# A change to a kernel

A Trainium2 kernel in raw Bass. Each change is traced through the code before it is run; then its result is given, and at the end why.

## The inputs

From the reference program:

~~~python
kernel_name = 'mk_decoder_postln_d2_seqx_r8_5cd9e2'
~~~

The reference program's inputs, by name, type and shape:

~~~text
x: float32 [32, 64, 128]
ctx_1024: float32 [32, 64, 128]
L0_attn_ln1_g: float32 [128]
L0_attn_ln1_b: float32 [128]
L0_attn_ln2_g: float32 [128]
L0_attn_ln2_b: float32 [128]
L0_attn_W1: float32 [128, 512]
L0_attn_b1: float32 [512]
L0_attn_W2: float32 [512, 128]
L0_attn_b2: float32 [128]
L0_xattn_Wq: float32 [128, 128]
L0_xattn_bq: float32 [128]
L0_xattn_Wk: float32 [128, 128]
L0_xattn_bk: float32 [128]
L0_xattn_Wv: float32 [128, 128]
L0_xattn_bv: float32 [128]
L0_xattn_Wo: float32 [128, 128]
L0_xattn_bo: float32 [128]
L0_ffn_wg: float32 [128, 8]
L0_ffn_w1: float32 [8, 128, 512]
L0_ffn_b1: float32 [8, 512]
L0_ffn_w2: float32 [8, 512, 128]
L0_ffn_b2: float32 [8, 128]
L1_attn_W_write: float32 [128, 128]
L1_attn_W_read: float32 [128, 128]
L1_attn_decay: float32 []
L1_attn_log_alpha: float32 []
L1_xattn_w: float32 [128]
L1_xattn_u: float32 [128]
L1_ffn_attention_mask: float32 [4, 1, 512, 512]
L1_ffn_position_ids: int32 [4, 512]
L1_ffn_router_w: float32 [128, 1]
L1_ffn_router_b: float32 [1]
L1_ffn_wq: float32 [128, 128]
L1_ffn_wk: float32 [128, 128]
L1_ffn_wv: float32 [128, 128]
L1_ffn_wo: float32 [128, 128]
L1_ffn_w1: float32 [128, 512]
L1_ffn_w2: float32 [512, 128]
L1_ffn_ln1: float32 [128]
L1_ffn_ln2: float32 [128]
~~~

## The kernel

This version passes the check below. Parts that the changes do not touch are left out, as marked.

~~~python
from contextlib import ExitStack
import numpy as np
import concourse.bass as bass
from concourse import mybir
F32 = mybir.dt.float32
BF16 = mybir.dt.bfloat16
I32 = mybir.dt.int32
ALU = mybir.AluOpType
ACT = mybir.ActivationFunctionType
AX = mybir.AxisListType.X
B, S, D = 32, 64, 128
T = B * S
P = 128
NT = T // P
NQ = NT // 4
H, HD = 16, 8
F = 512
FC = F // P
E, TOPK = 8, 2
CAP = TOPK * ((T + E - 1) // E)
LN_EPS = 1e-5
RMS_EPS = 1e-6
NEG = -1e30
KEEP = int(0.125 * S)
NSEL = KEEP - 1
BPS = P // KEEP
NS = B // BPS
BT = NT // NS
VW = 2 * (HD + 1)
def constants():
# ... lines 31 to 36 left out
    W = 16
    ok = (k[None] <= pos[:, None]) & (k[None] >= pos[:, None] - (W - 1)) & (k[None] <= 2 * pos[:, None] - (W - 1))
    c["window"] = np.where(ok, 0.0, NEG)
    npad = np.where(pos < W - 1, np.minimum(pos + 1, W - 1 - pos), 0)
# ... lines 41 to 51 left out
    c["row_index"] = np.tile(p[None, :], (P, 1))
    c["decay_steps"] = np.maximum(p[None, :] - 1 - p[:, None], 0)
    c["causal"] = same & (p[None, :] > p[:, None]) & (pos[:, None] > 0)
    c["steps"] = np.tile(np.maximum(k - 1.0, 0.0)[None], (P, 8))
    c["carry"] = np.tile((k > 0)[None], (P, 8))
    c["first_choice"] = np.tile(E - np.arange(E)[None], (P, 1))
    c["expert_base"] = np.tile((CAP * np.arange(E))[None], (P, 1))
# ... lines 59 to 62 left out
    c["inv_freq"] = np.tile((1.0 / np.float32(10000.0) ** (np.arange(0, HD, 2, dtype=np.float32) / np.float32(HD)))[None], (P, 1))
    c["scan_carry"] = np.tile((np.arange(2 * NT) > 0)[None], (P, E))
    at, cols = {}, []
# ... lines 66 to 68 left out
        at[name] = (n, a.shape[1])
# ... lines 70 to 72 left out
CONST_AT, CONST = constants()
def build(nc, io):
    with ExitStack() as ctx:
        def sb(name, shape, dt=F32):
            return ctx.enter_context(nc.sbuf_tensor(name, [P] + shape, dt))
        def sem(name):
            return ctx.enter_context(nc.semaphore(name))
        x_tok = sb("x_tok", [NT, D])
        x_side = sb("x_side", [NT, D])
        work = sb("work", [NT, D])
# ... lines 83 to 87 left out
        v_pair = sb("v_pair", [B, H // 2, VW])
        k_heads = sb("k_heads", [2, 2, 8, S])
        probs = sb("probs", [2, H * S])
        probsT = sb("probsT", [2, H * S])
        neg_max = sb("neg_max", [2, H])
        neg_max0 = sb("neg_max0", [4, H])
        pad_exp = sb("pad_exp", [4, H])
        denom = sb("denom", [2, H])
        r_denom = sb("r_denom", [2, H])
        stats = sb("stats", [NT, 6])
        mv = sb("mv", [NT, 2])
        var_e = sb("var_e", [NT, 1])
        rstd = sb("rstd", [NT, 1])
        neg_half = sb("neg_half", [NT])
        con = sb("con", [CONST.shape[1]])
        ident_bf = sb("ident_bf", [P], BF16)
# ... lines 104 to 137 left out
        ROUTE = {"onehot": 0, "logits": 256, "eq": 384, "gate": 512, "tot": 640, "run": 896, "at": 1152, "m0": 1408,
                 "m1": 1424, "c": 1440, "e": 1456, "gt": 1472, "tie": 1488, "ge": 1504}
        place = sb("place", [2, TOPK * NT], I32)
        expert_in = nc.dram_tensor("expert_in", (E * CAP + TOPK * T, D), F32, kind="Internal").ap()
        expert_out = nc.dram_tensor("expert_out", (E * CAP, D), F32, kind="Internal").ap()
        def expert_x(e):
            return q_diag[:, 2 * e:2 * e + 2].rearrange("p t g n -> p (t g) n")
        def expert_y(e):
            return probsT[:, e % 2, 0:512].rearrange("p (t d) -> p t d", d=D)
        def fetched(k, t):
            return x_side[:, t] if k == 0 else k_comp[:, t].rearrange("p g s -> p (g s)")
        def route(name, n):
            return routing[:, ROUTE[name]:ROUTE[name] + n]
        def sel(t):
            return mw1[:, t // 4, (t % 4) * P:(t % 4 + 1) * P]
        def selT(t):
            return mw1[:, 4 + t // 4, (t % 4) * P:(t % 4 + 1) * P]
        def rope_z(g, which, half):
            at = 3072 + g * 512 + which * 256 + half * P
            return hT_flat[:, at:at + P]
        def scrap(i):
            return probsT[:, :, :].rearrange("p a n -> p (a n)")[:, i * P:(i + 1) * P]
        def seqs(ap):
            return ap.rearrange("p (b s) -> p b s", s=S)
        def rec_b(q, i):
            return hT[:, q % 2, i]
        def con_at(name):
            a, n = CONST_AT[name]
            return con[:, a:a + n]
        ident = con_at("ident")
        COL = {"bq": 0, "bk": 2, "b1": 4, "u": 8, "w": 9, "ln1": 10, "ln2": 11, "router": 12, "decay": 13,
               "log_alpha": 14, "router_b": 15, "half_alpha": 16, "log_gamma": 17, "ed": 18, "eg": 19, "t": 20, "t2": 21, "t3": 22}
        def col(name, n=1):
            return cols[:, COL[name]:COL[name] + n]
        bank = ctx.enter_context(nc.psum_tensor("bank", [P, 8, 512], F32))
# ... lines 173 to 184 left out
        def names(stage, *what):
            return {n: sem(f"{stage}_{n}") for n in what}
        class Chain:
            def __init__(self, eng, s):
                self.eng, self.s, self.n = eng, s, 0
            def __call__(self, ins):
                self.n += 1
                ins.then_inc(self.s, 1)
                self.eng.wait_ge(self.s, self.n)
        def end_stage(eng, n):
            eng.drain().then_inc(stage_end, 1)
            eng.wait_ge(stage_end, 4 * n)
        ATT = ("spread", "scores", "shifted", "exp", "transposed", "evacuated", "weighted", "taken", "max", "pad")
        att = {s: names(s, *(ATT if s == "cross" else ATT[:-2])) for s in ("self", "cross", "slots")}
        LNS = ("stats", "rstd", "y", "yT", "yT_out")
        norm_sems = names("norm", *LNS)
        ln = {s: {**norm_sems, "tiles": NT * i, "quads": NQ * i}
              for i, s in enumerate(("ln1", "ln3", "ln4", "ln5", "ln6", "ln7", "ln8"))}
        ln["ln2"] = {**names("norm2", "stats", "rstd"), "tiles": 0, "quads": 0}
        s_h, s_hT, s_o, s_o_free, s_h_free = (sem(n) for n in ("ffn_h", "ffn_hT", "ffn_out", "ffn_out_free", "ffn_h_free"))
        s_mh, s_mhT, s_mo, s_mo_free, s_mh_free = (sem(n) for n in ("moe_h", "moe_hT", "moe_out", "moe_out_free", "moe_h_free"))
        s_side = sem("s_side")
        s_qkv, s_qv_free, s_k_free = sem("s_qkv"), sem("s_qv_free"), sem("s_k_free")
        s_oT, s_oTs, s_wo, s_wo_free = sem("s_oT"), sem("s_oTs"), sem("s_wo"), sem("s_wo_free")
        s_r = names("route", "logits", "chosen", "ranks", "gap", "exp", "slots")
        s_moe = names("experts", "zeroed", "placed", "turned", "xT", "out")
        s_moe_in = [sem(f"moe_in{e}") for e in range(E)]
# ... lines 212 to 217 left out
        block = ctx.enter_context(nc.Block())
        def head_view(ap):
            return ap.rearrange("p (h k) -> p h k", k=S)
        o_view = bank[:, 6, 0:H * (HD + 1)].rearrange("p (h e) -> p h e", e=HD + 1)
        def att_spread(pool, s, n):
            hm = con_at("head_of_row")[:, None, :, None].to_broadcast([P, 2, 8, S])
            for i in range(n):
                if i >= 2:
                    pool.wait_ge(s["scores"], i - 1)
                nc.gpsimd.tensor_tensor(k_heads[:, i % 2], k_comp[:, i, :, None, :].to_broadcast([P, 2, 8, S]),
                                        hm, ALU.mult).then_inc(s["spread"], 1)
        def att_pe(pe, s, n, mask_lhs, mask_of):
            def scores(i):
                pe.wait_ge(s["spread"], i + 1)
                if i >= 2:
                    pe.wait_ge(s["shifted"], i - 1)
                for g in (0, 1):
                    out = bank[:, 2 * (i % 2) + g, :]
                    nc.tensor.matmul(out, q_diag[:, i, g], k_heads[:, i % 2, g].rearrange("p h k -> p (h k)"),
                                     start=True, stop=False)
                    last = nc.tensor.matmul(out, mask_lhs, mask_of(i), start=False, stop=True)
                last.then_inc(s["scores"], 1)
            def turn(i):
                pe.wait_ge(s["exp"], i + 1)
                if i >= 1:
                    pe.wait_ge(s["evacuated"], i)
                for hp in range(H // 2):
                    last = nc.tensor.transpose(bank[:, 4 + hp // 4, (hp % 4) * P:(hp % 4 + 1) * P],
                                               probs[:, i % 2, hp * P:(hp + 1) * P], ident)
                last.then_inc(s["transposed"], 1)
            def weigh(i):
                pe.wait_ge(s["evacuated"], i + 1)
                if i >= 1:
                    pe.wait_ge(s["taken"], i)
                for b in (0, 1):
                    for hp in range(H // 2):
                        at = hp * P + b * S
                        last = nc.tensor.matmul(bank[b * S:(b + 1) * S, 6, hp * VW:(hp + 1) * VW],
                                                probsT[:, i % 2, at:at + S], v_pair[:, 2 * i + b, hp],
                                                start=True, stop=True)
                last.then_inc(s["weighted"], 1)
            for i in range(n + 2):
                if i < n:
                    scores(i)
                if 1 <= i <= n:
                    turn(i - 1)
                if i >= 2:
                    weigh(i - 2)
        def att_act(act, s, n, pad):
            def evac(i):
                act.wait_ge(s["transposed"], i + 1)
                if i >= 2:
                    act.wait_ge(s["weighted"], i - 1)
                nc.scalar.copy(probsT[:, i % 2], bank[:, 4:6, :].rearrange("p a n -> p (a n)")).then_inc(s["evacuated"], 1)
            for i in range(n):
                if i >= 1:
                    evac(i - 1)
                if pad:
                    act.wait_ge(s["max"], i + 1)
                    if i >= 4:
                        act.wait_ge(s["taken"], i - 3)
                    nc.scalar.activation(pad_exp[:, i % 4], neg_max0[:, i % 4], ACT.Exp).then_inc(s["pad"], 1)
                act.wait_ge(s["shifted"], i + 1)
                nc.scalar.activation(probs[:, i % 2], probs[:, i % 2], ACT.Exp).then_inc(s["exp"], 1)
            evac(n - 1)
        def att_dve(dve, s, n, pad, link):
            def shift(i):
                m = neg_max[:, i % 2]
                sc = bank[:, 2 * (i % 2):2 * (i % 2) + 2, :].rearrange("p a (h k) -> p (a h) k", k=S)
                dve.wait_ge(s["scores"], i + 1)
                link(nc.vector.tensor_reduce(m, sc, AX, ALU.max, negate=True))
                if pad:
                    link(nc.vector.tensor_scalar(m, m, con_at("pad_ceiling"), None, ALU.min))
                    if i >= 4:
                        dve.wait_ge(s["pad"], i - 3)
                    nc.vector.tensor_scalar(neg_max0[:, i % 4], m, 0.0, None, ALU.min).then_inc(s["max"], 1)
                if i >= 2:
                    dve.wait_ge(s["transposed"], i - 1)
                nc.vector.tensor_tensor(head_view(probs[:, i % 2]), sc, m[:, :, None].to_broadcast([P, H, S]),
                                        ALU.add).then_inc(s["shifted"], 1)
            def take(i):
                d, r = denom[:, i % 2], r_denom[:, i % 2]
                dve.wait_ge(s["weighted"], i + 1)
                if pad:
                    dve.wait_ge(s["pad"], i + 1)
                    link(nc.vector.scalar_tensor_tensor(d, pad_exp[:, i % 4], con_at("npad"), o_view[:, :, HD],
                                                        ALU.mult, ALU.add))
                    link(nc.vector.reciprocal(r, d))
                else:
                    link(nc.vector.reciprocal(r, o_view[:, :, HD]))
                nc.vector.tensor_tensor(work[:, i].rearrange("p (h d) -> p h d", d=HD), o_view[:, :, 0:HD],
                                        r[:, :, None].to_broadcast([P, H, HD]), ALU.mult).then_inc(s["taken"], 1)
            for i in range(n + 2):
                if i < n:
                    shift(i)
                if i >= 2:
                    take(i - 2)
        def ln_stats(s, t):
            def f(link):
                link(nc.vector.bn_stats(stats[:, t], work[:, t]))
                nc.vector.bn_aggr(mv[:, t], stats[:, t]).then_inc(s["stats"], 1)
            return f
        def ln_apply(dve, s, t, out):
            dve.wait_ge(s["rstd"], s["tiles"] + t + 1)
            return nc.vector.tensor_scalar(out, work[:, t], mv[:, t, 0:1], rstd[:, t], ALU.subtract, ALU.mult)
        def ln_dve(dve, s, link, head, tail, lag=2):
            for t in range(NT + lag):
                if t < NT:
                    head(t)
                    ln_stats(s, t)(link)
                if t >= lag:
                    tail(t - lag)
        def rstd_of(pool, s, t, link, eps=LN_EPS):
            pool.wait_ge(s["stats"], s["tiles"] + t + 1)
            link(nc.gpsimd.tensor_scalar(var_e[:, t], mv[:, t, 1:2], eps, None, ALU.add))
            nc.gpsimd.tensor_tensor(rstd[:, t], var_e[:, t], neg_half[:, t:t + 1], ALU.pow).then_inc(s["rstd"], 1)
        def ln_pool(pool, s, link, eps=LN_EPS):
            for t in range(NT):
                rstd_of(pool, s, t, link, eps)
        def ln_pe(pe, s, quad, src):
            bk = 6 + quad % 2
            if s["quads"] + quad >= 2:
                pe.wait_ge(s["yT_out"], s["quads"] + quad - 1)
            for j in range(4):
                t = 4 * quad + j
                pe.wait_ge(s["y"], s["tiles"] + t + 1)
                last = nc.tensor.transpose(bank[:, bk, j * P:(j + 1) * P], src[:, t], ident)
            last.then_inc(s["yT"], 1)
        def ln_act(act, s, quad):
            act.wait_ge(s["yT"], s["quads"] + quad + 1)
            nc.scalar.copy(xT[:, quad * 512:(quad + 1) * 512], bank[:, 6 + quad % 2, :]).then_inc(s["yT_out"], 1)
        LOADS = ((rows[:, :, :], "rows"), (cols[:, 0:16], "cols"), (aw1[:, :], "L0_attn_W1"),
# ... lines 350 to 354 left out
        N_W = len(LOADS)
        @block.sync
        def _(sp):
            sp.dma_start(con[:, :], io["const"]).then_inc(s_con, 16)
            sp.dma_start(k_comp[:, :, :, :], io["k_self"]).then_inc(s_attn_in, 16)
            sp.dma_start(q_diag[:, :, :, :], io["q_self"]).then_inc(s_attn_in, 16)
            sp.dma_start(v_pair[:, :, :, :], io["v_self"]).then_inc(s_attn_in, 16)
            sp.dma_start(x_tok[:, :, :], io["x"]).then_inc(s_x, 16)
            for dst, src in LOADS:
                sp.dma_start(dst, io[src]).then_inc(s_w, 16)
            sp.wait_ge(s_setup, 3)
            sp.dma_start(expert_in[0:E * CAP, :].rearrange("(n p) d -> p n d", p=P),
                         hT[:, 0, 0, None, 0:D].to_broadcast([P, E * CAP // P, D])).then_inc(s_moe["zeroed"], 16)
            sp.wait_ge(s_w, 16 * N_W)
            sp.wait_ge(s_x, 16)
# ... lines 370 to 376 left out
            for q in range(NQ):
                sp.wait_ge(ln["ln8"]["y"], ln["ln8"]["tiles"] + 4 * q + 4)
                sp.dma_start(io["out"][:, 4 * q:4 * q + 4], x_tok[:, 4 * q:4 * q + 4]).then_inc(s_out, 16)
            sp.wait_ge(s_out, 16 * NQ)
            sp.wait_ge(stage_end, 4)
        @block.gpsimd
        def _(pool):
# ... lines 384 to 386 left out
            link(nc.gpsimd.memset(hT[:, 0, 0, 0:D], 0.0))
            nc.gpsimd.memset(xT0[:, 0:1], 0.0).then_inc(s_setup, 1)
            pool.wait_ge(s_con, 16)
            pool.wait_ge(s_attn_in, 48)
            att_spread(pool, att["self"], NT)
            ln_pool(pool, ln["ln1"], link)
            for q in range(NQ):
                side = x_side[:, 4 * q:4 * q + 4]
                pool.wait_ge(ln["ln1"]["yT"], q + 1)
                tt(side, side, rows[:, 4:5].to_broadcast([P, 4, D]), ALU.add).then_inc(s_side, 1)
            for t in range(NT + 2):
                if t < NT:
                    rstd_of(pool, ln["ln2"], t, link)
                if t >= 2:
                    rstd_of(pool, ln["ln3"], t - 2, link)
            for q in range(NQ):
                pool.wait_ge(ln["ln3"]["y"], ln["ln3"]["tiles"] + 4 * q + 4)
                tt(x_side[:, 4 * q:4 * q + 4], x_tok[:, 4 * q:4 * q + 4], rows[:, 6:7].to_broadcast([P, 4, D]),
                   ALU.add).then_inc(s_side, 1)
# ... lines 406 to 409 left out
            for j in range(TOPK * NT):
                nc.gpsimd.indirect_dma_start(
                    out=expert_in[:, :], out_offset=bass.IndirectOffsetOnAxis(ap=place[:, 0, j:j + 1], axis=0),
                    in_=x_tok[:, j % NT], in_offset=None).then_inc(s_moe["placed"], 16)
            pool.wait_ge(s_moe["placed"], 16 * TOPK * NT)
            for b in (0, 1):
                pool.wait_ge(s_moe_st[b], 16 * (E // 2))
            for t in range(NT):
                for k in (0, 1):
                    nc.gpsimd.indirect_dma_start(
                        out=fetched(k, t), out_offset=None, in_=expert_out[:, :],
                        in_offset=bass.IndirectOffsetOnAxis(ap=place[:, 1, k * NT + t:k * NT + t + 1], axis=0))                        .then_inc(s_fetch[t % 4], 16)
                if t >= 2:
                    rstd_of(pool, ln["ln5"], t - 2, link)
            for t in range(NT - 2, NT):
                rstd_of(pool, ln["ln5"], t, link)
            ln_pool(pool, ln["ln6"], link, LN_EPS / 4)
            for q in range(NQ):
                if q >= 2:
                    pool.wait_ge(s_rec["sum"], q - 1)
                pool.wait_ge(s_rec["exp"], q + 1)
                tt(seqs(rec_b(q, 1))[:, :, 2:S], seqs(rec_b(q, 0))[:, :, 1:S - 1],
                   seqs(ctxT[:, q * 512:(q + 1) * 512])[:, :, 1:S - 1], ALU.mult).then_inc(s_rec["ekv"], 1)
                if q >= 1:
                    for t in range(4 * q - 4, 4 * q):
                        rstd_of(pool, ln["ln7"], t, link)
            for t in range(NT - 4, NT):
                rstd_of(pool, ln["ln7"], t, link)
            def rms(n):
                pool.wait_ge(s_slot["squares"], n)
                link(ts(slot_s[:, 2:4], slot_s[:, 0:2], 1.0 / D, RMS_EPS, ALU.mult, ALU.add))
                tt(slot_s[:, 4:6], slot_s[:, 2:4], neg_half[:, 0:2], ALU.pow).then_inc(s_slot["rms"], 1)
            rms(1)
            pool.wait_ge(s_slot["keys"], 1)
# ... lines 444 to 448 left out
        def _(pe):
            mm, tr = nc.tensor.matmul, nc.tensor.transpose
            def cols4(bk, j, n=P):
                return bank[:, bk, j * n:(j + 1) * n]
# ... lines 453 to 456 left out
            att_pe(pe, att["self"], NT, ident_bf[:, :], mb(0))
            pe.wait_ge(att["self"]["taken"], NT)
            pe.wait_ge(s_w, 16 * N_W)
            for q in range(NQ + 1):
# ... lines 461 to 480 left out
            for q in range(NQ):
# ... lines 482 to 487 left out
                for w, src, bk in ((wk, ctxT, b0 + 1), (wq, xT, b0)):
                    if src is xT:
                        pe.wait_ge(ln["ln3"]["yT_out"], ln["ln3"]["quads"] + q + 1)
                    sv = src[:, q * 512:(q + 1) * 512].rearrange("p (t b s) -> p t b s", b=2, s=S)
                    for g in (0, 1):
# ... lines 493 to 501 left out
            pe.wait_ge(s_qv_free, NQ)
            pe.wait_ge(s_k_free, NQ)
            att_pe(pe, att["cross"], NT, ident_bf[:, :], mb(1))
            for q in range(NQ + 3):
                if q < NQ:
                    if q >= 2:
                        pe.wait_ge(s_oTs, q - 1)
                    pe.wait_ge(att["cross"]["taken"], 4 * q + 4)
                    for j in range(4):
                        last = tr(cols4(q % 2, j), work[:, 4 * q + j], ident)
                    last.then_inc(s_oT, 1)
                if 1 <= q <= NQ:
                    u = q - 1
                    pe.wait_ge(s_oTs, u + 1)
                    if u >= 2:
                        pe.wait_ge(s_wo_free, 4 * (u - 1))
                    for j in range(4):
                        mm(cols4(2 + u % 2, j), probsT[:, u % 2, j * P:(j + 1) * P], wo[:, :], start=True, stop=True)\
                            .then_inc(s_wo, 1)
                if q == 2:
                    pe.wait_ge(att["cross"]["taken"], NT)
                if 2 <= q <= NQ + 1:
                    ln_pe(pe, ln["ln4"], q - 2, x_tok)
                if q >= 3:
                    u = q - 3
                    pe.wait_ge(ln["ln4"]["yT_out"], ln["ln4"]["quads"] + u + 1)
                    for t in range(4 * u, 4 * u + 4):
                        last = mm(bank[:, 5, t * E:(t + 1) * E], xT[:, t * P:(t + 1) * P], wg[:, :], start=True, stop=True)
            last.then_inc(s_r["logits"], 1)
            pe.wait_ge(s_r["chosen"], 1)
            oh = route("onehot", 2 * NT * E)
            mm(bank[:, 0, 0:256], con_at("earlier_row"), oh, start=True, stop=True).then_inc(s_r["ranks"], 1)
            mm(bank[:, 1, 0:256], con_at("ones"), oh, start=True, stop=True).then_inc(s_r["ranks"], 1)
            tr(bank[:, 3, 0:P], wcomb[:, P:2 * P], ident).then_inc(s_lin["w"], 1)
            pe.wait_ge(s_lin["w_sb"], 1)
            mm(bank[:, 2, 0:P], wcomb[:, 0:P], wcomb[:, 2 * P:3 * P], start=True, stop=True).then_inc(s_lin["w"], 1)
            pe.wait_ge(s_lin["w_sb"], 2)
            def turn_in(e):
                pe.wait_ge(s_moe_in[e], 16)
                if e >= 2:
                    pe.wait_ge(s_moe["xT"], e - 1)
                for j in range(4):
                    last = tr(cols4(6 + e % 2, j), expert_x(e)[:, j], ident)
                last.then_inc(s_moe["turned"], 1)
            turn_in(0)
            for e in range(E + 1):
                if e < E:
                    pe.wait_ge(s_moe["xT"], e + 1)
                    for f in range(FC):
                        if e >= 1:
                            pe.wait_ge(s_mhT, FC * (e - 1) + f + 1)
                        mm(bank[:, f], mw1[:, e, f * P:(f + 1) * P], probs[:, e % 2, 0:512], start=True, stop=True)                            .then_inc(s_mh, 1)
                if e + 1 < E:
                    turn_in(e + 1)
# ... lines 556 to 700 left out
        def _(act):
# ... lines 702 to 720 left out
                             ACT.Identity, bias=cols[:, COL["bk"] + g:COL["bk"] + g + 1])
                last.then_inc(s_k_free, 1)
            att_act(act, att["cross"], NT, True)
            for q in range(NQ + 2):
                if q < NQ:
                    act.wait_ge(s_oT, q + 1)
                    if q >= 2:
                        act.wait_ge(s_wo, 4 * (q - 1))
                    cp(probsT[:, q % 2, 0:512], bank[:, q % 2]).then_inc(s_oTs, 1)
                if q >= 2:
                    ln_act(act, ln["ln4"], q - 2)
            act.wait_ge(s_r["gap"], 1)
            A(route("e", NT), route("e", NT), ACT.Exp).then_inc(s_r["exp"], 1)
            link(A(col("t"), col("decay"), ACT.Exp, scale=-1.0))
            A(col("t3"), col("log_alpha"), ACT.Exp).then_inc(s_lin["consts"], 1)
            act.wait_ge(s_lin["one_plus"], 1)
            link(A(col("log_gamma"), col("t2"), ACT.Ln))
            link(nc.scalar.mul(col("log_gamma"), col("log_gamma"), -1.0))
            A(decay[:, :], con_at("decay_steps"), ACT.Exp, scale=col("log_gamma")).then_inc(s_lin["consts"], 1)
            act.wait_ge(s_lin["w"], 1)
            cp(wcomb[:, 2 * P:3 * P], bank[:, 3, 0:P]).then_inc(s_lin["w_sb"], 1)
            act.wait_ge(s_lin["w"], 2)
            cp(wcomb[:, 3 * P:4 * P], bank[:, 2, 0:P]).then_inc(s_lin["w_sb"], 1)
            def input_out(e):
                act.wait_ge(s_moe["turned"], e + 1)
                if e >= 2:
                    act.wait_ge(s_mh, FC * (e - 1))
                cp(probs[:, e % 2, 0:512], bank[:, 6 + e % 2]).then_inc(s_moe["xT"], 1)
            input_out(0)
            for e in range(E):
# ... lines 751 to 811 left out
        def _(dve):
# ... lines 813 to 820 left out
            dve.wait_ge(s_w, 16 * N_W)
            s = ln["ln1"]
            def head(t):
                link(tt(work[:, t], work[:, t], x_tok[:, t], ALU.add))
            def tail(t):
                link(ln_apply(dve, s, t, x_side[:, t]))
                link(tt(x_side[:, t], x_side[:, t], rows[:, 0], ALU.mult))
                tt(x_side[:, t], x_side[:, t], rows[:, 1], ALU.add).then_inc(s["y"], 1)
            ln_dve(dve, s, link, head, tail)
            for t in range(NT + 4):
                if t < NT:
                    dve.wait_ge(s_side, t // 4 + 1)
                    dve.wait_ge(s_o, t + 1 if t < 0 else 4 * (t // 4) + 4)
                    x = tt(work[:, t], bank[:, 4 + (t // 4) % 2, (t % 4) * P:(t % 4 + 1) * P], x_side[:, t], ALU.add)
                    x.then_inc(s_o_free, 1)
                    dve.wait_ge(s_o_free, t + 1)
                    ln_stats(ln["ln2"], t)(link)
                if 2 <= t < NT + 2:
                    u = t - 2
                    link(ln_apply(dve, ln["ln2"], u, work[:, u]))
                    link(tt(work[:, u], work[:, u], rows[:, 2], ALU.mult))
                    link(tt(work[:, u], work[:, u], rows[:, 3], ALU.add))
                    link(tt(work[:, u], work[:, u], x_tok[:, u], ALU.add))
                    ln_stats(ln["ln3"], u)(link)
                if t >= 4:
                    ln_apply(dve, ln["ln3"], t - 4, x_tok[:, t - 4]).then_inc(ln["ln3"]["y"], 1)
            for q in range(NQ):
                b0 = 3 * (q % 2)
                dve.wait_ge(s_qkv, q + 1)
# ... lines 850 to 862 left out
            def head(t):
                dve.wait_ge(s_wo, 4 * (t // 4) + 4)
                dve.wait_ge(s_side, NQ + t // 4 + 1)
                tt(work[:, t], bank[:, 2 + (t // 4) % 2, (t % 4) * P:(t % 4 + 1) * P], x_side[:, t], ALU.add).then_inc(s_wo_free, 1)
                dve.wait_ge(s_wo_free, t + 1)
            def tail(t):
                ln_apply(dve, ln["ln4"], t, x_tok[:, t]).then_inc(ln["ln4"]["y"], 1)
            ln_dve(dve, s, link, head, tail)
            def v3(name):
                return route(name, NT * E).rearrange("p (t e) -> p t e", e=E)
            def over_e(ap):
                return ap[:, :, None].to_broadcast([P, NT, E])
# ... lines 875 to 879 left out
            for k in (0, 1):
# ... lines 881 to 889 left out
                else:
                    last.then_inc(s_r["chosen"], 1)
            tt(route("e", NT), route("m1", NT), route("m0", NT), ALU.subtract).then_inc(s_r["gap"], 1)
            dve.wait_ge(s_r["exp"], 1)
            link(ts(route("m0", NT), route("e", NT), 1.0, None, ALU.add))
# ... lines 895 to 923 left out
            for e in range(E):
# ... lines 925 to 927 left out
                tt(expert_y(e), bank[:, 4 + e % 2].rearrange("p (t d) -> p t d", d=D),
                   mb2[:, e:e + 1].to_broadcast([P, 4, D]), ALU.add).then_inc(s_moe["out"], 1)
            def head(t):
                dve.wait_ge(s_fetch[t % 4], 32 * (t // 4 + 1))
                link(stt(work[:, t], fetched(0, t), route("m0", NT)[:, t:t + 1], x_tok[:, t], ALU.mult, ALU.add))
                link(stt(work[:, t], fetched(1, t), route("m1", NT)[:, t:t + 1], work[:, t], ALU.mult, ALU.add))
            def tail(t):
                ln_apply(dve, s, t, x_tok[:, t]).then_inc(s["y"], 1)
            ln_dve(dve, s, link, head, tail)
            s = ln["ln6"]
            for q in range(NQ + 2):
                if q < NQ:
                    dve.wait_ge(s_lin["scores"], q + 1)
                    if q >= 2:
                        dve.wait_ge(s_lin["read"], 4 * (q - 1))
                    tt(probs[:, q % 2, 0:512].rearrange("p (t n) -> p t n", n=P), bank[:, q % 2].rearrange("p (t n) -> p t n", n=P),
                       decay[:, None, :].to_broadcast([P, 4, P]), ALU.mult).then_inc(s_lin["masked"], 1)
                if 1 <= q <= NQ:
                    for t in range(4 * q - 4, 4 * q):
                        dve.wait_ge(s_lin["read"], 4 * q)
                        stt(work[:, t], bank[:, 4 + (q - 1) % 2, (t % 4) * P:(t % 4 + 1) * P], col("half_alpha"), x_tok[:, t],
                            ALU.mult, ALU.add).then_inc(s_lin["taken"], 1)
                        dve.wait_ge(s_lin["taken"], t + 1)
                        ln_stats(s, t)(link)
                if q >= 2:
                    for t in range(4 * q - 8, 4 * q - 4):
                        ln_apply(dve, s, t, x_tok[:, t]).then_inc(s["y"], 1)
            s = ln["ln7"]
            for j in (0, 1):
# ... lines 957 to 1014 left out
            def squares_of(src):
                for g in range(NS):
                    last = stt(scrap(g + 4 * (src is slot_x)), src[:, g], 1.0, src[:, g], ALU.mult, ALU.mult,
                               accum_out=slot_s[:, g:g + 1])
                last.then_inc(s_slot["squares"], 1)
            def scaled(src, n):
                dve.wait_ge(s_slot["rms"], n)
                for g in range(NS):
                    last = ts(hT_flat[:, g * P:(g + 1) * P], src[:, g], slot_s[:, 4 + g:5 + g], None, ALU.mult)
                last.then_inc(s_slot["hn"], 1)
# ... lines 1025 to 1074 left out
            s = ln["ln8"]
            def head(t):
                dve.wait_ge(s_sel["back"], t // 4 + 1)
                link(stt(work[:, t], x_tok[:, t], ge[:, t:t + 1], bank[:, 4 + t // 4, (t % 4) * P:(t % 4 + 1) * P], ALU.mult, ALU.add))
            def tail(t):
                ln_apply(dve, s, t, x_tok[:, t]).then_inc(s["y"], 1)
            ln_dve(dve, s, link, head, tail)
            end_stage(dve, 1)
def lay_out(i):
# ... lines 1084 to 1099 left out
    a["rows"] = np.tile(np.stack([f(n) for n in ("L0_attn_ln1_g", "L0_attn_ln1_b", "L0_attn_ln2_g", "L0_attn_ln2_b",
                                                 "L0_attn_b2", "L0_xattn_bv", "L0_xattn_bo", "L0_xattn_bo")])[None], (P, 1, 1))
    one = lambda n: np.broadcast_to(f(n).reshape(1, 1), (P, 1))
    two = lambda n: np.tile(f(n).reshape(2, 64).T, (2, 1))
# ... lines 1104 to 1115 left out
    a["mb2"] = np.tile(f("L0_ffn_b2")[None], (P, 1, 1))
# ... lines 1117 to 1129 left out
def kernel(**inputs):
    import concourse.bacc as bacc
    from concourse.bass_utils import run_bass_kernel_spmd
    nc = bacc.Bacc("TRN2", target_bir_lowering=False, num_devices=1)
    arrays = {f"in_{n}": v for n, v in lay_out(inputs).items()}
    io = {n[3:]: nc.dram_tensor(n, v.shape, mybir.dt.from_np(v.dtype), kind="ExternalInput").ap() for n, v in arrays.items()}
    io["out"] = nc.dram_tensor("out", (P, NT, D), F32, kind="ExternalOutput").ap()
    build(nc, io)
    r = run_bass_kernel_spmd(nc, [arrays], core_ids=[0])
    return np.ascontiguousarray(np.asarray(r.results[0]["out"]).transpose(1, 0, 2)).reshape(B, S, D)
~~~

## The check

Each version is built for the chip and then run in the instruction-level simulator with its race detector on. The run must end, and the outputs must be finite and agree with the reference within bounds. A version can fail by a data race, a semaphore race, a deadlock, NaN or inf, wrong values, a read of memory that it has not written, or a refusal by the build. The simulator fills memory that was never written with NaN and refuses most reads of bytes that still belong to an earlier tile.

## Change 1, to the kernel above

~~~diff
--- before.py
+++ after.py
@@ -90,14 +90,15 @@
         probs = sb("probs", [2, H * S])
         probsT = sb("probsT", [2, H * S])
         neg_max = sb("neg_max", [2, H])
+        neg_cap = sb("neg_cap", [2, H])
         neg_max0 = sb("neg_max0", [4, H])
         pad_exp = sb("pad_exp", [4, H])
         denom = sb("denom", [2, H])
         r_denom = sb("r_denom", [2, H])
         stats = sb("stats", [NT, 6])
         mv = sb("mv", [NT, 2])
-        var_e = sb("var_e", [NT, 1])
-        rstd = sb("rstd", [NT, 1])
+        var_e = sb("var_e", [NT])
+        rstd = sb("rstd", [NT])
         neg_half = sb("neg_half", [NT])
         con = sb("con", [CONST.shape[1]])
         ident_bf = sb("ident_bf", [P], BF16)
@@ -187,10 +188,14 @@
         class Chain:
             def __init__(self, eng, s):
                 self.eng, self.s, self.n = eng, s, 0
-            def __call__(self, ins):
+            def mark(self, ins):
                 self.n += 1
                 ins.then_inc(self.s, 1)
-                self.eng.wait_ge(self.s, self.n)
+                return self.n
+            def wait(self, n):
+                self.eng.wait_ge(self.s, n)
+            def __call__(self, ins):
+                self.wait(self.mark(ins))
         def end_stage(eng, n):
             eng.drain().then_inc(stage_end, 1)
             eng.wait_ge(stage_end, 4 * n)
@@ -205,7 +210,7 @@
         s_mh, s_mhT, s_mo, s_mo_free, s_mh_free = (sem(n) for n in ("moe_h", "moe_hT", "moe_out", "moe_out_free", "moe_h_free"))
         s_side = sem("s_side")
         s_qkv, s_qv_free, s_k_free = sem("s_qkv"), sem("s_qv_free"), sem("s_k_free")
-        s_oT, s_oTs, s_wo, s_wo_free = sem("s_oT"), sem("s_oTs"), sem("s_wo"), sem("s_wo_free")
+        s_oT, s_oTs, s_wo = sem("s_oT"), sem("s_oTs"), sem("s_wo")
         s_r = names("route", "logits", "chosen", "ranks", "gap", "exp", "slots")
         s_moe = names("experts", "zeroed", "placed", "turned", "xT", "out")
         s_moe_in = [sem(f"moe_in{e}") for e in range(E)]
@@ -218,7 +223,8 @@
         block = ctx.enter_context(nc.Block())
         def head_view(ap):
             return ap.rearrange("p (h k) -> p h k", k=S)
-        o_view = bank[:, 6, 0:H * (HD + 1)].rearrange("p (h e) -> p h e", e=HD + 1)
+        def o_view(i):
+            return bank[:, 6 + i % 2, 0:H * VW].rearrange("p (a b h e) -> p a b h e", b=2, h=2, e=HD + 1)
         def att_spread(pool, s, n):
             hm = con_at("head_of_row")[:, None, :, None].to_broadcast([P, 2, 8, S])
             for i in range(n):
@@ -247,14 +253,12 @@
                 last.then_inc(s["transposed"], 1)
             def weigh(i):
                 pe.wait_ge(s["evacuated"], i + 1)
-                if i >= 1:
-                    pe.wait_ge(s["taken"], i)
-                for b in (0, 1):
-                    for hp in range(H // 2):
-                        at = hp * P + b * S
-                        last = nc.tensor.matmul(bank[b * S:(b + 1) * S, 6, hp * VW:(hp + 1) * VW],
-                                                probsT[:, i % 2, at:at + S], v_pair[:, 2 * i + b, hp],
-                                                start=True, stop=True)
+                if i >= 2:
+                    pe.wait_ge(s["taken"], i - 1)
+                for hp in range(H // 2):
+                    last = nc.tensor.matmul(bank[:, 6 + i % 2, 2 * hp * VW:2 * (hp + 1) * VW],
+                                            probsT[:, i % 2, hp * P:(hp + 1) * P], v_pair[:, 2 * i:2 * i + 2, hp],
+                                            start=True, stop=True)
                 last.then_inc(s["weighted"], 1)
             for i in range(n + 2):
                 if i < n:
@@ -281,59 +285,80 @@
                 nc.scalar.activation(probs[:, i % 2], probs[:, i % 2], ACT.Exp).then_inc(s["exp"], 1)
             evac(n - 1)
         def att_dve(dve, s, n, pad, link):
-            def shift(i):
-                m = neg_max[:, i % 2]
-                sc = bank[:, 2 * (i % 2):2 * (i % 2) + 2, :].rearrange("p a (h k) -> p (a h) k", k=S)
-                dve.wait_ge(s["scores"], i + 1)
-                link(nc.vector.tensor_reduce(m, sc, AX, ALU.max, negate=True))
-                if pad:
-                    link(nc.vector.tensor_scalar(m, m, con_at("pad_ceiling"), None, ALU.min))
-                    if i >= 4:
-                        dve.wait_ge(s["pad"], i - 3)
-                    nc.vector.tensor_scalar(neg_max0[:, i % 4], m, 0.0, None, ALU.min).then_inc(s["max"], 1)
-                if i >= 2:
-                    dve.wait_ge(s["transposed"], i - 1)
-                nc.vector.tensor_tensor(head_view(probs[:, i % 2]), sc, m[:, :, None].to_broadcast([P, H, S]),
-                                        ALU.add).then_inc(s["shifted"], 1)
-            def take(i):
-                d, r = denom[:, i % 2], r_denom[:, i % 2]
-                dve.wait_ge(s["weighted"], i + 1)
-                if pad:
-                    dve.wait_ge(s["pad"], i + 1)
-                    link(nc.vector.scalar_tensor_tensor(d, pad_exp[:, i % 4], con_at("npad"), o_view[:, :, HD],
-                                                        ALU.mult, ALU.add))
-                    link(nc.vector.reciprocal(r, d))
-                else:
-                    link(nc.vector.reciprocal(r, o_view[:, :, HD]))
-                nc.vector.tensor_tensor(work[:, i].rearrange("p (h d) -> p h d", d=HD), o_view[:, :, 0:HD],
-                                        r[:, :, None].to_broadcast([P, H, HD]), ALU.mult).then_inc(s["taken"], 1)
-            for i in range(n + 2):
-                if i < n:
-                    shift(i)
-                if i >= 2:
-                    take(i - 2)
+            def step(i, j):
+                if i is not None:
+                    m, capped = neg_max[:, i % 2], neg_cap[:, i % 2]
+                    sc = bank[:, 2 * (i % 2):2 * (i % 2) + 2, :].rearrange("p a (h k) -> p (a h) k", k=S)
+                    dve.wait_ge(s["scores"], i + 1)
+                    have_m = link.mark(nc.vector.tensor_reduce(m, sc, AX, ALU.max, negate=True))
+                if j is not None:
+                    d, r = denom[:, j % 2], r_denom[:, j % 2]
+                    sums = o_view(j)[:, :, 0, :, HD]
+                    dve.wait_ge(s["weighted"], j + 1)
+                    if pad:
+                        dve.wait_ge(s["pad"], j + 1)
+                        have_d = link.mark(nc.vector.scalar_tensor_tensor(
+                            d.rearrange("p (a h) -> p a h", h=2), pad_exp[:, j % 4].rearrange("p (a h) -> p a h", h=2),
+                            con_at("npad"), sums, ALU.mult, ALU.add))
+                    else:
+                        have_r = link.mark(nc.vector.reciprocal(r.rearrange("p (a h) -> p a h", h=2), sums))
+                if i is not None:
+                    link.wait(have_m)
+                    if pad:
+                        if i >= 4:
+                            dve.wait_ge(s["pad"], i - 3)
+                        nc.vector.tensor_scalar(neg_max0[:, i % 4], m, 0.0, None, ALU.min).then_inc(s["max"], 1)
+                        have_m = link.mark(nc.vector.tensor_scalar(capped, m, con_at("pad_ceiling"), None, ALU.min))
+                        m = capped
+                if j is not None and pad:
+                    link.wait(have_d)
+                    have_r = link.mark(nc.vector.reciprocal(r, d))
+                if i is not None:
+                    link.wait(have_m)
+                    if i >= 2:
+                        dve.wait_ge(s["transposed"], i - 1)
+                    nc.vector.tensor_tensor(head_view(probs[:, i % 2]), sc, m[:, :, None].to_broadcast([P, H, S]),
+                                            ALU.add).then_inc(s["shifted"], 1)
+                if j is not None:
+                    link.wait(have_r)
+                    for b in (0, 1):
+                        w = slice(64 * b, 64 * b + 64)
+                        last = nc.vector.tensor_tensor(
+                            work[w, j].rearrange("p (a h d) -> p a h d", h=2, d=HD), o_view(j)[w, :, b, :, 0:HD],
+                            r_denom[w, j % 2].rearrange("p (a h) -> p a h", h=2)[:, :, :, None].to_broadcast([64, H // 2, 2, HD]),
+                            ALU.mult)
+                    last.then_inc(s["taken"], 1)
+            for i in range(n + 3):
+                step(i if i < n else None, i - 3 if i >= 3 else None)
         def ln_stats(s, t):
             def f(link):
                 link(nc.vector.bn_stats(stats[:, t], work[:, t]))
                 nc.vector.bn_aggr(mv[:, t], stats[:, t]).then_inc(s["stats"], 1)
             return f
         def ln_apply(dve, s, t, out):
-            dve.wait_ge(s["rstd"], s["tiles"] + t + 1)
-            return nc.vector.tensor_scalar(out, work[:, t], mv[:, t, 0:1], rstd[:, t], ALU.subtract, ALU.mult)
-        def ln_dve(dve, s, link, head, tail, lag=2):
+            dve.wait_ge(s["rstd"], s["quads"] + t // 4 + 1)
+            return nc.vector.tensor_scalar(out, work[:, t], mv[:, t, 0:1], rstd[:, t:t + 1], ALU.subtract, ALU.mult)
+        def ln_dve(dve, s, link, head, tail, lag=8):
+            summed, told = {}, {}
             for t in range(NT + lag):
                 if t < NT:
-                    head(t)
-                    ln_stats(s, t)(link)
+                    summed[t] = link.mark(head(t))
+                if 1 <= t <= NT:
+                    link.wait(summed[t - 1])
+                    told[t - 1] = link.mark(nc.vector.bn_stats(stats[:, t - 1], work[:, t - 1]))
+                if 2 <= t <= NT + 1:
+                    link.wait(told[t - 2])
+                    nc.vector.bn_aggr(mv[:, t - 2], stats[:, t - 2]).then_inc(s["stats"], 1)
                 if t >= lag:
                     tail(t - lag)
-        def rstd_of(pool, s, t, link, eps=LN_EPS):
-            pool.wait_ge(s["stats"], s["tiles"] + t + 1)
-            link(nc.gpsimd.tensor_scalar(var_e[:, t], mv[:, t, 1:2], eps, None, ALU.add))
-            nc.gpsimd.tensor_tensor(rstd[:, t], var_e[:, t], neg_half[:, t:t + 1], ALU.pow).then_inc(s["rstd"], 1)
+        def rstd_of(pool, s, q, link, eps=LN_EPS):
+            t = 4 * q
+            pool.wait_ge(s["stats"], s["tiles"] + t + 4)
+            link(nc.gpsimd.tensor_scalar(var_e[:, t:t + 4], mv[:, t:t + 4, 1], eps, None, ALU.add))
+            nc.gpsimd.tensor_tensor(rstd[:, t:t + 4], var_e[:, t:t + 4], neg_half[:, t:t + 4], ALU.pow).then_inc(s["rstd"], 1)
         def ln_pool(pool, s, link, eps=LN_EPS):
-            for t in range(NT):
-                rstd_of(pool, s, t, link, eps)
+            for q in range(NQ):
+                rstd_of(pool, s, q, link, eps)
         def ln_pe(pe, s, quad, src):
             bk = 6 + quad % 2
             if s["quads"] + quad >= 2:
@@ -394,11 +419,11 @@
                 side = x_side[:, 4 * q:4 * q + 4]
                 pool.wait_ge(ln["ln1"]["yT"], q + 1)
                 tt(side, side, rows[:, 4:5].to_broadcast([P, 4, D]), ALU.add).then_inc(s_side, 1)
-            for t in range(NT + 2):
-                if t < NT:
-                    rstd_of(pool, ln["ln2"], t, link)
-                if t >= 2:
-                    rstd_of(pool, ln["ln3"], t - 2, link)
+            for q in range(NQ + 1):
+                if q < NQ:
+                    rstd_of(pool, ln["ln2"], q, link)
+                if q >= 1:
+                    rstd_of(pool, ln["ln3"], q - 1, link)
             for q in range(NQ):
                 pool.wait_ge(ln["ln3"]["y"], ln["ln3"]["tiles"] + 4 * q + 4)
                 tt(x_side[:, 4 * q:4 * q + 4], x_tok[:, 4 * q:4 * q + 4], rows[:, 6:7].to_broadcast([P, 4, D]),
@@ -415,14 +440,15 @@
             for b in (0, 1):
                 pool.wait_ge(s_moe_st[b], 16 * (E // 2))
             for t in range(NT):
+                if t >= 4:
+                    pool.wait_ge(ln["ln5"]["stats"], ln["ln5"]["tiles"] + t - 3)
                 for k in (0, 1):
                     nc.gpsimd.indirect_dma_start(
                         out=fetched(k, t), out_offset=None, in_=expert_out[:, :],
                         in_offset=bass.IndirectOffsetOnAxis(ap=place[:, 1, k * NT + t:k * NT + t + 1], axis=0))                        .then_inc(s_fetch[t % 4], 16)
-                if t >= 2:
-                    rstd_of(pool, ln["ln5"], t - 2, link)
-            for t in range(NT - 2, NT):
-                rstd_of(pool, ln["ln5"], t, link)
+                if t % 4 == 1 and t >= 5:
+                    rstd_of(pool, ln["ln5"], t // 4 - 1, link)
+            rstd_of(pool, ln["ln5"], NQ - 1, link)
             ln_pool(pool, ln["ln6"], link, LN_EPS / 4)
             for q in range(NQ):
                 if q >= 2:
@@ -431,10 +457,8 @@
                 tt(seqs(rec_b(q, 1))[:, :, 2:S], seqs(rec_b(q, 0))[:, :, 1:S - 1],
                    seqs(ctxT[:, q * 512:(q + 1) * 512])[:, :, 1:S - 1], ALU.mult).then_inc(s_rec["ekv"], 1)
                 if q >= 1:
-                    for t in range(4 * q - 4, 4 * q):
-                        rstd_of(pool, ln["ln7"], t, link)
-            for t in range(NT - 4, NT):
-                rstd_of(pool, ln["ln7"], t, link)
+                    rstd_of(pool, ln["ln7"], q - 1, link)
+            rstd_of(pool, ln["ln7"], NQ - 1, link)
             def rms(n):
                 pool.wait_ge(s_slot["squares"], n)
                 link(ts(slot_s[:, 2:4], slot_s[:, 0:2], 1.0 / D, RMS_EPS, ALU.mult, ALU.add))
@@ -502,7 +526,7 @@
             pe.wait_ge(s_qv_free, NQ)
             pe.wait_ge(s_k_free, NQ)
             att_pe(pe, att["cross"], NT, ident_bf[:, :], mb(1))
-            for q in range(NQ + 3):
+            for q in range(NQ + 4):
                 if q < NQ:
                     if q >= 2:
                         pe.wait_ge(s_oTs, q - 1)
@@ -514,16 +538,14 @@
                     u = q - 1
                     pe.wait_ge(s_oTs, u + 1)
                     if u >= 2:
-                        pe.wait_ge(s_wo_free, 4 * (u - 1))
+                        pe.wait_ge(ln["ln4"]["stats"], ln["ln4"]["tiles"] + 4 * (u - 1))
                     for j in range(4):
                         mm(cols4(2 + u % 2, j), probsT[:, u % 2, j * P:(j + 1) * P], wo[:, :], start=True, stop=True)\
                             .then_inc(s_wo, 1)
-                if q == 2:
-                    pe.wait_ge(att["cross"]["taken"], NT)
-                if 2 <= q <= NQ + 1:
-                    ln_pe(pe, ln["ln4"], q - 2, x_tok)
-                if q >= 3:
-                    u = q - 3
+                if 3 <= q <= NQ + 2:
+                    ln_pe(pe, ln["ln4"], q - 3, x_tok)
+                if q >= 4:
+                    u = q - 4
                     pe.wait_ge(ln["ln4"]["yT_out"], ln["ln4"]["quads"] + u + 1)
                     for t in range(4 * u, 4 * u + 4):
                         last = mm(bank[:, 5, t * E:(t + 1) * E], xT[:, t * P:(t + 1) * P], wg[:, :], start=True, stop=True)
@@ -721,14 +743,14 @@
                              ACT.Identity, bias=cols[:, COL["bk"] + g:COL["bk"] + g + 1])
                 last.then_inc(s_k_free, 1)
             att_act(act, att["cross"], NT, True)
-            for q in range(NQ + 2):
+            for q in range(NQ):
                 if q < NQ:
                     act.wait_ge(s_oT, q + 1)
                     if q >= 2:
                         act.wait_ge(s_wo, 4 * (q - 1))
                     cp(probsT[:, q % 2, 0:512], bank[:, q % 2]).then_inc(s_oTs, 1)
-                if q >= 2:
-                    ln_act(act, ln["ln4"], q - 2)
+            for q in range(NQ):
+                ln_act(act, ln["ln4"], q)
             act.wait_ge(s_r["gap"], 1)
             A(route("e", NT), route("e", NT), ACT.Exp).then_inc(s_r["exp"], 1)
             link(A(col("t"), col("decay"), ACT.Exp, scale=-1.0))
@@ -821,13 +843,13 @@
             dve.wait_ge(s_w, 16 * N_W)
             s = ln["ln1"]
             def head(t):
-                link(tt(work[:, t], work[:, t], x_tok[:, t], ALU.add))
+                return tt(work[:, t], work[:, t], x_tok[:, t], ALU.add)
             def tail(t):
                 link(ln_apply(dve, s, t, x_side[:, t]))
                 link(tt(x_side[:, t], x_side[:, t], rows[:, 0], ALU.mult))
                 tt(x_side[:, t], x_side[:, t], rows[:, 1], ALU.add).then_inc(s["y"], 1)
             ln_dve(dve, s, link, head, tail)
-            for t in range(NT + 4):
+            for t in range(NT + 12):
                 if t < NT:
                     dve.wait_ge(s_side, t // 4 + 1)
                     dve.wait_ge(s_o, t + 1 if t < 0 else 4 * (t // 4) + 4)
@@ -835,15 +857,15 @@
                     x.then_inc(s_o_free, 1)
                     dve.wait_ge(s_o_free, t + 1)
                     ln_stats(ln["ln2"], t)(link)
-                if 2 <= t < NT + 2:
-                    u = t - 2
+                if 6 <= t < NT + 6:
+                    u = t - 6
                     link(ln_apply(dve, ln["ln2"], u, work[:, u]))
                     link(tt(work[:, u], work[:, u], rows[:, 2], ALU.mult))
                     link(tt(work[:, u], work[:, u], rows[:, 3], ALU.add))
                     link(tt(work[:, u], work[:, u], x_tok[:, u], ALU.add))
                     ln_stats(ln["ln3"], u)(link)
-                if t >= 4:
-                    ln_apply(dve, ln["ln3"], t - 4, x_tok[:, t - 4]).then_inc(ln["ln3"]["y"], 1)
+                if t >= 12:
+                    ln_apply(dve, ln["ln3"], t - 12, x_tok[:, t - 12]).then_inc(ln["ln3"]["y"], 1)
             for q in range(NQ):
                 b0 = 3 * (q % 2)
                 dve.wait_ge(s_qkv, q + 1)
@@ -863,8 +885,7 @@
             def head(t):
                 dve.wait_ge(s_wo, 4 * (t // 4) + 4)
                 dve.wait_ge(s_side, NQ + t // 4 + 1)
-                tt(work[:, t], bank[:, 2 + (t // 4) % 2, (t % 4) * P:(t % 4 + 1) * P], x_side[:, t], ALU.add).then_inc(s_wo_free, 1)
-                dve.wait_ge(s_wo_free, t + 1)
+                return tt(work[:, t], bank[:, 2 + (t // 4) % 2, (t % 4) * P:(t % 4 + 1) * P], x_side[:, t], ALU.add)
             def tail(t):
                 ln_apply(dve, ln["ln4"], t, x_tok[:, t]).then_inc(ln["ln4"]["y"], 1)
             ln_dve(dve, s, link, head, tail)
@@ -930,7 +951,7 @@
             def head(t):
                 dve.wait_ge(s_fetch[t % 4], 32 * (t // 4 + 1))
                 link(stt(work[:, t], fetched(0, t), route("m0", NT)[:, t:t + 1], x_tok[:, t], ALU.mult, ALU.add))
-                link(stt(work[:, t], fetched(1, t), route("m1", NT)[:, t:t + 1], work[:, t], ALU.mult, ALU.add))
+                return stt(work[:, t], fetched(1, t), route("m1", NT)[:, t:t + 1], work[:, t], ALU.mult, ALU.add)
             def tail(t):
                 ln_apply(dve, s, t, x_tok[:, t]).then_inc(s["y"], 1)
             ln_dve(dve, s, link, head, tail)
@@ -1075,7 +1096,7 @@
             s = ln["ln8"]
             def head(t):
                 dve.wait_ge(s_sel["back"], t // 4 + 1)
-                link(stt(work[:, t], x_tok[:, t], ge[:, t:t + 1], bank[:, 4 + t // 4, (t % 4) * P:(t % 4 + 1) * P], ALU.mult, ALU.add))
+                return stt(work[:, t], x_tok[:, t], ge[:, t:t + 1], bank[:, 4 + t // 4, (t % 4) * P:(t % 4 + 1) * P], ALU.mult, ALU.add)
             def tail(t):
                 ln_apply(dve, s, t, x_tok[:, t]).then_inc(s["y"], 1)
             ln_dve(dve, s, link, head, tail)
~~~

### Trace

1. Hunks in order.
   - `neg_cap` is new; `var_e` and `rstd` become [NT].
   - `Chain` is split into `mark` and `wait`.
   - `s_wo_free` is dropped.
   - `o_view(i)` picks bank 6 + i%2, 288 columns.
   - `weigh` issues 8 matmuls of 36 columns instead of 16 of 18.
   - `att_dve` becomes `step(i, i-3)` over n+3 trips.
   - `ln_apply` and `rstd_of` count `rstd` per quad.
   - `ln_dve` pipelines with lag 8.
   - The pool loops for ln2/ln3, ln5 and ln7 go per quad, and ln5's fetch gains a `stats` wait.
   - PE's post-cross loop runs NQ+4 trips; ACT splits its loop.
   - DVE's ln2/ln3 lags become 6 and 12; heads return their instruction.

2. Shapes in `weigh`. T=2048, NT=16, NQ=4, VW=18. The stationary operand is `probsT[:, i % 2, hp * P:(hp + 1) * P]`, 128 by 128, whose columns are both sequences' queries. The moving operand `v_pair[:, 2 * i:2 * i + 2, hp]` has 2×18 elements. Output is columns 36hp to 36hp+35, the last ending at 288, inside one 512-column bank. `"p (a b h e) "` with a=8, b=2, h=2, e=9 gives 36hp + 18b + 9h + e, which matches. The out view is flat while the moving view is 2×18. Both hold 36 elements in the same order; no printed line shows whether the builder compares more than that.

3. Are the results the right ones? Rows 64b to 64b+63 take `o_view(j)[w, :, b, :, 0:HD]`, so each row uses its own sequence's values. The denominator uses b=0's column HD for all rows. That is right if column HD is the ones column for every sequence. The lines that fill `v_pair` are left out, but the old code read a key sum from that same column for each sequence, so a value-independent column is implied. All operands of the take are [64, 8, 2, 8]: three free dims, as in the pool's existing `k_heads` product. Its SBUF input `r_denom[w]` and the output start on the same partition, and only one tensor input is PSUM.

4. `start=True` eight times in one bank: each clears bits over the bank × quadrants. The Trainium skill's PSUM page says only bits are cleared, not data, and each group here is a single matmul, so earlier columns survive.

5. Bank reuse. weigh(2) writes bank 6 and waits `taken` ≥ 1, so take(0) has left bank 6; weigh(3) waits 2. take(j)'s first half carries no increment, but VectorE is strict FIFO by the skill's TensorE page, so the second half's increment covers it. Bank 7 is new to attention. For cross, its former user is ln3's `ln_pe`; `pe.wait_ge(ln["ln3"]["yT_out"], ...)` for q=0..3 precedes `att_pe`. Whether the slots stage calls these helpers is in left-out lines.

6. Does lag 3 deadlock? Step(5) waits `scores` ≥ 6 and `weighted` ≥ 3. PE's trip 4 issues weigh(2), needing `evacuated` 3 and `taken` 1, which step 3 gives. Scores(5) needs `shifted` 4, from step 3. `transposed` ≥ 4 is turn(3) in trip 4, fed by exp(3). ACT's pad(5) waits `taken` ≥ 2, from step 4. The last steps 16, 17, 18 take 13, 14, 15; PE's trips 15 to 17 weigh them, and weigh(15) needs `taken` 14, that is take(13), step 16. No cycle.

7. Chain with several marks in flight: reduce marks n, the stt or reciprocal marks n+1, then `link.wait(have_m)` asks n. One in-order engine increments, so value n can only mean the reduce has ended. Every consumer (`capped`, `reciprocal(r, d)`, the shift, the take) has its own wait on its producer's mark. Does taking `neg_max0` before the cap change it? For `pad_ceiling` ≥ 0, min(min(m,c),0) = min(m,0); a ceiling that admits a zero pad score is 0, and where npad is 0 the value is multiplied away. The constant's line is left out.

8. `ln_dve`. Trip 5: head(5) marked; wait on head(4); bn_stats(4); wait on bn_stats(3); bn_aggr(3) raises `stats` to 4. Pool then writes rstd 0..3, needed by tail(0) at trip 8. Last: bn_aggr(15) at trip 17 before tail(9), which needs quad 2 only. `rstd` gains 4 per norm, matching the `"quads"` offsets. ln1's head(15) reads work written by take(15), with own-chain waits on later instructions in between.

9. ln2/ln3 share `stats`, `mv`, `rstd`. DVE trip 9 finishes ln3 stats of tile 3, after ln2's applies of tiles 0..3. Only then may pool write ln3's rstd 0..3 (`s["tiles"] + t + 4`), so no live value is overwritten. Progress: ln2 quad 1 needs trip 7, wanted at trip 10; ln3 quad 0 needs trip 9, wanted at 12; ln2 quad 2 needs trip 11, wanted at 14; ln3 quad 3 needs trip 21, wanted at 24. Fine.

10. Cross output. Removed: the `s_wo_free` waits and `taken` NT at q==2. Bank 2 at u=2 waits ln4 `stats` 32+4, past heads 0..3. That needs DVE trip 5 and `s_wo` 8, issued at q=2. At q=4, u=3 waits 32+8, which needs trip 9 and `s_wo` 12 from q=3. `ln_pe` first writes bank 6 at q=3, where `4 * q + 4` is already 16, so every take is done. It needs y of tile 3 at trip 11, head(11), supplied by u=2 just before. ACT's four copies need only `s_oT` and `s_wo` ≤ 8, issued by q=3; `ln_act(0)` follows, freeing bank 6 for quad 2 at q=5. Logits run q=4..7, u=0..3.

11. ln5. Fetch t≥4 reuses `s_fetch[t % 4]`; `stats` ≥ tiles + t − 3 proves tile t−4 was consumed, so no semaphore mixing. At t=13, after its fetch, quad 2 waits 12 stats: trip 13, head(13) fetched; the tail before it is tile 4, quad 1 from t=9. The final quad needs trip 17, whose preceding tail is tile 8. No cycle.

12. ln6 applies a quad one outer trip after its stats, so quad `rstd` suits it. ln7's DVE code is left out; its pool side is only regrouped. ln8's head returns its stt. `mv[:, t:t + 4, 1]` is a legal stride-2 read.

13. Nothing printed fails. The riskiest access is `ln_pe` into bank 6 after cross, closed by `pe.wait_ge(att["cross"]["taken"], 4 * q + 4)` at q=3. Residual doubt lies in the matmul view shapes and the unseen slots and ln7 lines. The forecast is that the version passes.

Verdict before the run: it passes the check (chance of passing: 80 in 100).

### Result

The version passed the check.

## Why change 1 passed

A near version failed with a semaphore race:

~~~text
SemaphoreRace: DVE (I-4194) waits for semaphore $183 moe_fetched0 >= 32, which can be met by Pool (I-370) (incremented it to 16), Pool (I-373) (incremented it to 32) and also by Pool (I-394) (incremented it to 48), Pool (I-397) (incremented it to 64): on hardware the wait may pass after either.
~~~

From that version to this one:

~~~diff
--- before.py
+++ after.py
@@ -441,4 +441,6 @@
                 pool.wait_ge(s_moe_st[b], 16 * (E // 2))
             for t in range(NT):
+                if t >= 4:
+                    pool.wait_ge(ln["ln5"]["stats"], ln["ln5"]["tiles"] + t - 3)
                 for k in (0, 1):
                     nc.gpsimd.indirect_dma_start(
~~~

The near version breaks in the ln5 fetch loop. Sixteen tiles share four semaphores, `s_fetch[t % 4]`, and DVE waits `32 * (t // 4 + 1)`: 32 for tile 0, 64 for tile 4.

In the kernel before the change, `rstd_of(pool, ln["ln5"], t - 2, link)` at t=3 waited for the stats of tile 1, so tile 0 was consumed before fetch 4. The change makes that call per quad, first at t=5, after fetches 4 and 5. That protection goes.

The added line replaces it: `pool.wait_ge(ln["ln5"]["stats"], ln["ln5"]["tiles"] + t - 3)`. With `tiles` = 48, fetch 4 waits for 49, tile 0's `bn_aggr`. DVE issues in order, so its wait for 32 has passed by then.

The near version lacks exactly this wait and its guard `if t >= 4:`. Its message shows `moe_fetched0 >= 32` reachable by I-370 and I-373 (to 16 and 32), and by I-394 and I-397 (to 48 and 64); likely the pairs of tiles 0 and 4. The deciding rule is behind the message: an increment that a wait did not count but that can fill its count must be ordered after the wait or after the increments that the wait counted. The Trainium skill's DMA page gives the same hazard: two DMAs in flight on one semaphore can fill each other's count. The near version on a chip: not run.

The trace in hindsight. The forecast was right. Step 11 decided it: `stats` ≥ tiles + t − 3 "proves tile t−4 was consumed, so no semaphore mixing", which is what the near run confirms. Step 13 ranked the bank 6 write as riskiest, while the near run points at step 11's place.

Steps 3 (the ones column of `v_pair`), 5 (the slots stage), 7 (`pad_ceiling`) and 12 (ln7's DVE code) rested on left-out lines. For this check the pass settles those, and step 2's doubt whether the builder takes a flat output beside a 2×18 moving view.

To carry over. When per-tile waits are merged into per-group waits in a loop that also issues DMAs on rotating semaphores, check that each reuse of a semaphore still follows the consumer's wait on its previous use, or the increments which that wait counted.
